# A change to a kernel

A Trainium2 kernel in raw Bass. Each change is traced through the code before it is run; then its result is given, and at the end why.

## The inputs

From the reference program:

~~~python
kernel_name = 'mk_seq_preln_d1_jaxref_r8_412ad1'
_drawn_inputs = setup_inputs
def setup_inputs(seed: int=0):
    np.random.seed(seed)
    _w = jnp.asarray
    def _L0_attn_setup():
        import jax, jax.numpy as jnp
        import numpy as np
        HIDDEN = 256
        N_HEADS = 16
        HEAD_DIM = HIDDEN // N_HEADS
        def rotate_half(x):
            x1, x2 = jnp.split(x, 2, axis=-1)
            return jnp.concatenate([-x2, x1], axis=-1)
        key = jax.random.key(seed)
        k0, k1, k2, k3, k4 = jax.random.split(key, 5)
        B, S = (1, 256)
        scale = 1.0 / np.sqrt(HIDDEN)
        return {'hidden_states': jax.random.normal(k0, (B, S, HIDDEN), dtype=jnp.float32), 'Wq': jax.random.normal(k1, (HIDDEN, HIDDEN), dtype=jnp.float32) * scale, 'Wk': jax.random.normal(k2, (HIDDEN, HIDDEN), dtype=jnp.float32) * scale, 'Wv': jax.random.normal(k3, (HIDDEN, HIDDEN), dtype=jnp.float32) * scale, 'Wo': jax.random.normal(k4, (HIDDEN, HIDDEN), dtype=jnp.float32) * scale, 'gate': jnp.zeros((1, N_HEADS, 1, 1), dtype=jnp.float32)}
    _L0_attn_in = _L0_attn_setup()
    def _L0_ffn_setup():
        import jax, jax.numpy as jnp
        import numpy as np
        B, S, H, F, E, K = (2, 128, 256, 688, 8, 2)
        key = jax.random.key(seed)
        k0, k1, k2, k3, k4 = jax.random.split(key, 5)
        x = jax.random.normal(k0, (B, S, H), dtype=jnp.float32)
        router_w = jax.random.normal(k1, (E, H), dtype=jnp.float32) * 0.02
        gate_w = jax.random.normal(k2, (E, F, H), dtype=jnp.float32) * 0.02
        up_w = jax.random.normal(k3, (E, F, H), dtype=jnp.float32) * 0.02
        down_w = jax.random.normal(k4, (E, H, F), dtype=jnp.float32) * 0.02
        return {'x': x, 'router_w': router_w, 'gate_w': gate_w, 'up_w': up_w, 'down_w': down_w}
    _L0_ffn_in = _L0_ffn_setup()
    _d = {'L0_attn_hidden_states': _L0_attn_in['hidden_states'], 'L0_attn_Wq': _L0_attn_in['Wq'], 'L0_attn_Wk': _L0_attn_in['Wk'], 'L0_attn_Wv': _L0_attn_in['Wv'], 'L0_attn_Wo': _L0_attn_in['Wo'], 'L0_attn_gate': _L0_attn_in['gate'], 'L0_ffn_router_w': _L0_ffn_in['router_w'], 'L0_ffn_gate_w': _L0_ffn_in['gate_w'], 'L0_ffn_up_w': _L0_ffn_in['up_w'], 'L0_ffn_down_w': _L0_ffn_in['down_w']}
    _x0 = _d['L0_attn_hidden_states']
    _d['L0_attn_hidden_states'] = jax.random.normal(jax.random.fold_in(jax.random.key(seed), 1), (1, 1024, 256), dtype=_x0.dtype)
    del _x0
    return _d
def setup_inputs(seed=0):
    import zlib
    import numpy as np
    out = dict(_drawn_inputs(seed))
    spreads = {'L0_attn_gate': (0.0, 0.8)}
    factors = {'L0_ffn_router_w': 3.276,
     'L0_ffn_gate_w': 2.879,
     'L0_ffn_up_w': 2.855,
     'L0_ffn_down_w': 2.86}
    for name, (base, spread) in spreads.items():
        noise = np.random.default_rng([zlib.crc32(name.encode()), seed]).standard_normal(out[name].shape)
        drawn = base * np.exp(spread * noise) if base else spread * noise
        out[name] = jnp.asarray(drawn.astype(out[name].dtype))
    for name, factor in factors.items():
        out[name] = (out[name] * factor).astype(out[name].dtype)
    return out
~~~

## The kernel

This version passes the check below. Parts that the changes do not touch are left out, as marked.

~~~python
import math
from contextlib import ExitStack
import concourse.bass as bass
from concourse import mybir
from concourse.alu_op_type import AluOpType as ALU
import numpy as np
ACT = mybir.ActivationFunctionType
F32, BF16, U32, I32 = mybir.dt.float32, mybir.dt.bfloat16, mybir.dt.uint32, mybir.dt.int32
AX = mybir.AxisListType
P = 128
T, H, NH = 1024, 256, 16
HD = H // NH
TT, HB = T // P, H // P
HALF = T // 2
E, F, K = 8, 688, 2
FB = [P, P, P, P, 88, 88]
FO = [sum(FB[:i]) for i in range(len(FB))]
FN = F // 2
UR = 32
PER = P // UR
CAP = 2 * P + UR
ENDS = 2
TILES = ([("A", e) for e in range(E - ENDS)] + [("M", m) for m in range(E // PER)] + [("B", e) for e in range(E)]
         + [("A", e) for e in range(E - ENDS, E)])
NT = len(TILES)
DIRECT = NT - ENDS
MORE = (T - CAP + P - 1) // P
NMORE = 16
NSLOT = (E * T) + P
ROW = H + 3
EPS = 1e-5
NQ = NH // 4
UNITS = 2 * NQ
STEPS = 32
GROUPS = 6
QPART = [0, 0, 1, 1, 0, 2]
KPART = [0, 1, 0, 1, 2, 0]
SROWS = GROUPS * HD
LEAD = 44
PEEL = 11
MINUS_ONES = float(np.array(0xBF80BF80, np.uint32).view(np.float32))
C_ID, C_MASK, C_TRI, C_LTI, C_J, C_IOTA = 0, 128, 256, 384, 448, 456
C_COUNT = C_IOTA + E
C_PAD = C_COUNT + NMORE
C_TOK = C_PAD + 1
C_LIST = C_TOK + TT
NCONST = C_LIST + E
def constants():
    c = np.zeros((P, NCONST), np.float32)
    p = np.arange(P)
    c[:, C_ID:C_ID + P] = np.eye(P)
    c[:, C_MASK:C_MASK + P] = p[:, None] // HD == p[None] // HD
    c[:, C_TRI:C_TRI + P] = p[:, None] < p[None]
    e = np.arange(E)
    c[:, C_LTI:C_LTI + E * E] = (e[None] <= e[:, None]).reshape(-1)
    c[:, C_J:C_J + MORE] = CAP + np.arange(MORE) * P
    c[:, C_IOTA:C_IOTA + E] = e
    c[:, C_COUNT:C_COUNT + NMORE] = np.arange(NMORE)
    c[:, C_PAD] = T + p
    c[:, C_TOK:C_TOK + TT] = np.arange(TT) * P + p[:, None]
    c[:, C_LIST:C_LIST + E] = e * T
    inv_freq = np.float32(1) / np.float32(10000) ** (np.arange(0, H, 2, dtype=np.float32) / np.float32(H))
    angle = inv_freq[:, None] * np.arange(T, dtype=np.float32)[None]
    return c, np.stack([np.cos(angle), np.sin(angle)], 1).astype(np.float32)
def block_kernel(nc, x_d, w_d, rope_d, const_d, gate_d, router_d, gu_d, dn_d, out_d):
    ctx = ExitStack()
    with ctx:
        WORDS = 53200
        mem = ctx.enter_context(nc.sbuf_tensor("mem", [P, WORDS], F32))
        psum = ctx.enter_context(nc.psum_tensor("psum", [P, 8, 512], F32))
        def words(at, *shape, dt=F32, parts=P):
            n = int(np.prod(shape))
            v = mem[0:parts, at:at + (n if dt != BF16 else n // 2)]
            if dt != F32:
                v = v.bitcast(dt)
            names = "abcd"[:len(shape)]
            if len(shape) > 1:
                v = v.rearrange(f"p ({' '.join(names)}) -> p {' '.join(names)}",
                                **dict(zip(names, shape)))
            return v
        G = 0
        gu = words(G, E, HB, 2 * F)
        xn = words(G, TT, H)
        kfeat_tok = words(G, TT, H)
        xnT = words(G + 2048, HB, T)
        qfeat = words(G + 2048, HB, T)
        rope = words(G + 4096, 2, T)
        relu = words(G + 4096, HB, T)
        wqkv = words(G + 6144, 3, HB, H)
        kT = words(G + 7680, HB, T)
        qT = words(G + 9728, HB, T)
        parts = words(G + 11776, 2, 3, HB, T, dt=BF16)
        tmp = words(G + 17920, 4, HALF)
        kfeat = words(G + 19968, HB, T)
        late = G + (E - 1) * HB * 2 * F
        osb = words(late, 2, HALF)
        combT = words(late + 1024, HB, HALF)
        xn2T = words(late + 1024, HB, HALF)
        A = E * HB * 2 * F
        dn = words(A, len(FB), E, H)
        kst = words(A, NQ, 4, T, dt=BF16)
        qst = words(A + 8192, 4, 4, HALF, dt=BF16)
        max_ones = mem[SROWS:SROWS + 2, A:A + 2 * NQ * T]
        prob = words(A + 12288, 8, HALF)
        resid = words(A + 12288, 2, HB, HALF)
        tmp_odd = words(A + 14336, 4, HALF)
        at = [A + 16384]
        def keep(*shape, dt=F32, parts=P):
            n = int(np.prod(shape))
            n = n if dt != BF16 else (n + 1) // 2
            v = words(at[0], *shape, dt=dt, parts=parts)
            at[0] += n
            return v
        x = keep(TT, H)
        b_v = at[0]
        v = keep(TT, HB, P + 8)
        vst = keep(2, TT, 4, 32)
        lin = keep(TT, H)
        b_end = at[0]
        comb = keep(4, H)
        wo = keep(HB, H)
        const = keep(NCONST)
        xn2 = keep(4, K, ROW)
        state = keep(HB, P + 8)
        stat = keep(TT, 6)
        mv = keep(TT, 2)
        rstd = keep(TT)
# ... lines 128 to 165 left out
        tau = keep(NMORE, E)
        tau_n = keep(NMORE, E)
        delta = keep(E)
        ex_f = keep(NMORE)
        ex_n = keep(NMORE)
        ex_r = keep(NMORE)
        ex_i = keep(NMORE, dt=I32)
        row_i = keep(NMORE, dt=I32)
        more_f = keep(1)
        more_i = keep(2, dt=I32)
        meta = keep(2, 3)
        off = keep(3)
        weight_y = keep(NT + 1)
        token_y = keep(NT + 1, K, dt=U32)
        assert at[0] <= WORDS, at[0]
        at[0] = b_v
        xg = keep(2, ROW)
        xgT = keep(2, HB, P)
        act_g = keep(2, F)
        hid = keep(2, F)
        hidT = keep(2, len(FB), P)
        yt = keep(3, H)
        assert at[0] <= b_end, at[0] - b_end
        ident = const[:, C_ID:C_ID + P]
        parts_d = nc.dram_tensor("parts_d", [2, 3, H, T], BF16).ap()
        xg_d = nc.dram_tensor("xg_d", [NSLOT, ROW], F32).ap()
        sum_d = nc.dram_tensor("sum_d", [T + P, H], F32).ap()
        def sem(name):
            return ctx.enter_context(nc.semaphore(name))
        x_in = [sem(f"x_in{i}") for i in range(4)]
        w_in = [sem(f"w_in{i}") for i in range(3)]
        rope_in, ident_in, const_in, gate_in, wo_in, router_in = (sem(n) for n in
            ("rope_in", "ident_in", "const_in", "gate_in", "wo_in", "router_in"))
        ones_set, kst_set, xg_set, xg_filled = (sem(n) for n in ("ones_set", "kst_set", "xg_set", "xg_filled"))
        dve_step = sem("dve_step")
        var_ready, rstd_ready, xn_ready, xnT_ps, xnT_ready = (sem(n) for n in
            ("var_ready", "rstd_ready", "xn_ready", "xnT_ps", "xnT_ready"))
        qk_ps, rope_mul, rope_ready = sem("qk_ps"), sem("rope_mul"), sem("rope_ready")
        hi_ready, res_ready, mid_ready, lo_ready = (sem(n) for n in ("hi_ready", "res_ready", "mid_ready", "lo_ready"))
        part_out = [[sem(f"part_out{i}_{s}") for s in range(3)] for i in range(4)]
        v_ps, v_ready = sem("v_ps"), sem("v_ready")
        neg_ready, relu_ready, nexp_ready, feat_ready = (sem(n) for n in
            ("neg_ready", "relu_ready", "nexp_ready", "feat_ready"))
# ... lines 209 to 216 left out
        oT_ps, oT_read = sem("oT_ps"), sem("oT_read")
        combT_ps, combT_ready, wo_ps, x2_ready, xn2_ready, xn2T_ps, xn2T_ready = (sem(n) for n in
            ("combT_ps", "combT_ready", "wo_ps", "x2_ready", "xn2_ready", "xn2T_ps", "xn2T_ready"))
        lg_ps, lg_read, top_ready, pexp_ready, chosen_ready, rank_ps = (sem(n) for n in
            ("lg_ps", "lg_read", "top_ready", "pexp_ready", "chosen_ready", "rank_ps"))
# ... lines 222 to 229 left out
        xgT_ps, xgT_ready, gu_ps, silu_ready, hid_ready = (sem(n) for n in
            ("xgT_ps", "xgT_ready", "gu_ps", "silu_ready", "hid_ready"))
        hidT_ps, hidT_ready, y_ps, y_ready, y_added = (sem(n) for n in
            ("hidT_ps", "hidT_ready", "y_ps", "y_ready", "y_added"))
        out_done = sem("out_done")
        QK_IDX = [(0, 0), (0, 1), (1, 0), (1, 1)]
# ... lines 236 to 240 left out
        ALL = STEPS * UNITS
        def attention(eng, steps):
            for t in range(PEEL):
                steps(0, t)
            with eng.Fori(0, NQ // 2) as i:
                for t in range(PEEL, 2 * STEPS + PEEL):
                    steps(i, t)
            for t in range(PEEL, NQ * STEPS):
                steps(NQ // 2, t)
        LW = P + 8
        LIN = [list(range(g, min(g + 3, HB * TT))) for g in range(0, HB * TT, 3)]
        LIN_BANK = [4, 5, 6, 7, 6, 7]
        LIN_STEP = [29, 31, 33, 39, 41, 43]
        def bank(hf, idx):
            return (4, 6, 5, 4, 6, 7, 6, 6)[idx] if hf else 7
        TAIL = ALL - LEAD + 4
        LAST = STEPS * (UNITS - 1)
        FIRST_X = ALL - 14
        TURN, RETURN = 9, 15
        def has_seven(n):
            u, r = n // STEPS, n % STEPS
            return n >= PEEL and n < NQ * STEPS + TURN - 2 and (r >= RETURN or r < TURN - 2)
# ... lines 263 to 266 left out
        def score_bank(n, t):
            if isinstance(n, int):
                return n % 4 if n >= TAIL else RING[n]
            assert all(RING[k + t] == RING[t + 2 * STEPS] for k in range(0, NQ // 2 * 2 * STEPS, 2 * STEPS)), t
            return RING[t]
        def steps_back(n, t):
            at = n if isinstance(n, int) else t + 2 * STEPS
            d = next((d for d in range(1, at + 1) if RING[at - d] == RING[at]), None)
            return None if d is None or RING[at] == 7 and d > 5 else d
        def last_in_seven(n, t):
            at = n if isinstance(n, int) else t + 2 * STEPS
            return n - next(d for d in range(at) if at - d < TAIL and RING[at - d] == 7)
        POST = {NQ * STEPS + n: w for n, w in {
# ... lines 280 to 286 left out
        SIDE = {NQ * STEPS + n: w for n, w in {
# ... lines 288 to 293 left out
        def shared(t):
            return TILES[t][0] == "M"
        def experts(t):
            kind, e = TILES[t]
            return range(PER * e, PER * e + PER) if kind == "M" else (e,)
        def loads(t):
            return sum(PER if shared(n) else 1 for n in range(t % 2, t + 1, 2))
        def adds(t):
            return sum(K if shared(n) else 1 for n in range(t + 1))
        def needs(t):
            return E if any(E - 1 in experts(n) for n in range(t + 1)) else E - 1
        def place(i, t):
            return 2 * i + t // STEPS, t % STEPS, 2 * STEPS * i + t
        block = ctx.enter_context(nc.Block())
        @block.sync
        def _(sp):
# ... lines 310 to 317 left out
            def parts_out(i):
                w, hf = QK_IDX[i]
                for s, ready in enumerate((hi_ready, mid_ready, lo_ready)):
                    sp.wait_ge(ready, i + 1)
                    sp.dma_start(pv[w, s][:, :, cols(hf)], parts[:, w, s, :, cols(hf)]).then_inc(part_out[i][s], 16)
            def k_stack(qd, done):
                for g in range(GROUPS):
                    src = parts_d[0, KPART[g]].rearrange("(q j r) t -> q r j t", j=4, r=HD)[qd]
                    sp.dma_start(kst[g * HD:(g + 1) * HD, qd], src).then_inc(done, 16)
            def q_stack(qd, hf, sl, groups=range(GROUPS)):
                for g in groups:
                    src = parts_d[1, QPART[g]].rearrange("(q j r) t -> q r j t", j=4, r=HD)[qd]
                    sp.dma_start(qst[g * HD:(g + 1) * HD, sl], src[:, :, cols(hf)]).then_inc(q_in, 16)
            def max_rows(u, sl):
                sp.wait_ge(mT_ready, u + 1)
                dst = qst[SROWS:SROWS + 2, sl].rearrange("p j (k b q) -> p (j k) b q", b=4, q=32)
                for b in range(4):
                    sp.dma_start(dst[:, :, b], mT[32 * b:32 * b + 32]).then_inc(mrow_in, 16)
# ... lines 336 to 362 left out
            def start_sum(hf):
                sp.wait_ge(x2_ready, 2 * hf + 2)
                sp.dma_start(sum_d[hf * HALF:(hf + 1) * HALF].rearrange("(n p) h -> p n h", p=P),
                             x[:, 4 * hf:4 * hf + 4]).then_inc(sum_init, 16)
            def load_xg(t):
                kind, e = TILES[t]
                if kind == "M":
                    for j in range(PER):
                        row = (PER * e + j) * T + 2 * P
                        sp.dma_start(xg[UR * j:UR * j + UR, t % 2], xg_d[row:row + UR, :]).then_inc(xg_in[t % 2], 16)
                else:
                    row = e * T + (P if kind == "B" else 0)
                    sp.dma_start(xg[:, t % 2], xg_d[row:row + P, :]).then_inc(xg_in[t % 2], 16)
# ... lines 376 to 388 left out
            def copy_out():
                sp.dma_start(out_v.rearrange("(p n) h -> p (n h)", p=P),
                             sum_d[0:T].rearrange("(p n) h -> p (n h)", p=P)).then_inc(out_done, 16)
            sp.wait_ge(y_added, 16 * adds(DIRECT - 1))
            copy_out()
            sp.wait_ge(more_ready, 2)
            some = sp.value_load(more_i[0:1, 0:1], min_val=0, max_val=1)
            more = sp.value_load(more_i[0:1, 1:2], min_val=0, max_val=NMORE)
            sp.wait_ge(out_done, 16)
            sp.wait_ge(y_added, 16 * adds(NT - 1))
            with sp.If(some):
                sp.wait_ge(more_again, 16 * ENDS)
                with sp.Fori(0, NMORE) as i:
                    with sp.If_lt(sp.to_reg(i), more):
# ... lines 403 to 409 left out
        def _(pool):
# ... lines 411 to 417 left out
            def reciprocal_root(c, n):
                pool.wait_ge(var_ready, n)
                nc.gpsimd.tensor_tensor(rstd[:, c], rstd[:, c], half_c[:, c], ALU.pow).then_inc(rstd_ready, 1)
            for g in range(4):
                reciprocal_root(slice(2 * g, 2 * g + 2), g + 1)
            for i, (w, hf) in enumerate(QK_IDX):
# ... lines 424 to 426 left out
                nc.gpsimd.tensor_tensor(o[:, 0, c], m[:, 0], m[:, 1], ALU.subtract)
                nc.gpsimd.tensor_tensor(o[:, 1, c], m[:, 2], m[:, 3], ALU.add).then_inc(rope_ready, 1)
            tv = tmp.rearrange("p (b h) c -> p b (h c)", b=HB)
            for i, dst in enumerate((kfeat, qfeat)):
                pool.wait_ge(relu_ready, i + 1)
                pool.wait_ge(nexp_ready, i + 1)
                if i == 1:
                    pool.wait_ge(v_ps, 4)
                nc.gpsimd.tensor_tensor(dst, relu, tv, ALU.add).then_inc(feat_ready, 1)
            def stage_v(u, sl, qd):
                c = qd % 2 * 4 * HD
                src = v[:, :, qd // 2, c:c + 4 * HD].rearrange("p n (j c) -> p n j c", c=HD)
                nc.gpsimd.tensor_copy(vst[:, sl, :, :, 0:HD], src).then_inc(v_staged, 1)
# ... lines 440 to 447 left out
            def fill(lo, hi):
                pool.dma_start(xg_d[lo:hi].rearrange("(n p) h -> p n h", p=P),
                               xn2[:, 0, 0:1].to_broadcast([P, (hi - lo) // P, ROW])).then_inc(xg_filled, 16)
            for e in range(E):
                for m in range(2):
# ... lines 453 to 455 left out
                    elif e < E - 1:
                        pool.dma_start(gu[:, e], gu_d[:, e]).then_inc(gu_in, 16)
                    else:
                        fill(E * T, NSLOT)
                if e in (2, 4, 6):
# ... lines 461 to 464 left out
            def scatter(hf):
                pool.wait_ge(slot_ready, hf + 1)
                for n in range(4):
                    for k in range(K):
                        pool.indirect_dma_start(
                            out=xg_d, out_offset=bass.IndirectOffsetOnAxis(ap=slot[:, hf, k, n:n + 1], axis=0),
                            in_=xn2[:, n, k], in_offset=None).then_inc(scattered[hf], 16)
            def second_exp(hf):
                pool.wait_ge(top_ready, hf + 1)
                nc.gpsimd.tensor_tensor(pw_e, e_base, pw_d, ALU.pow).then_inc(pexp_ready, 1)
            reciprocal_root(slice(0, 4), 5)
            for u in (UNITS - 2, UNITS - 1):
                pool.wait_ge(av_ps, 8 * (u - 1))
                stage_v(u, u % 2, u % NQ)
                if u == UNITS - 2:
                    second_exp(0)
            pool.wait_ge(xg_filled, 16 * (E + 1))
            scatter(0)
            def load_down(chunks):
                for c in chunks:
                    pool.dma_start(dn[0:FB[c], c], dn_d[FO[c]:FO[c] + FB[c]]).then_inc(dn_in, 16)
            def add_rows(t, k, to, done):
                pool.indirect_dma_start(
                    out=to, out_offset=bass.IndirectOffsetOnAxis(ap=token_y[:, t, k:k + 1], axis=0),
                    in_=yt[:, t % 3], in_offset=None, compute_op=ALU.add).then_inc(done, 16)
            def add_y(t):
                if t:
                    pool.wait_ge(y_added, 16 * adds(t - 1))
                if t == DIRECT:
                    pool.wait_ge(out_done, 16)
                pool.wait_ge(y_ready, t + 1)
                for k in range(K if shared(t) else 1):
                    if k:
                        pool.wait_ge(y_added, 16 * adds(t) - 16)
                    add_rows(t, k, sum_d if t < DIRECT else out_v, y_added)
            pool.wait_ge(sct_ps, LAST)
            load_down((0, 1, 2, 4))
            pool.wait_ge(sct_ps, ALL)
            load_down((3, 5))
            reciprocal_root(slice(4, 8), 6)
            second_exp(1)
            pool.wait_ge(lg_ps, 2)
            pool.dma_start(gu[:, E - 1], gu_d[:, E - 1]).then_inc(gu_in, 16)
            scatter(1)
            pool.wait_ge(sum_init, 48)
            for t in range(NT):
                add_y(t)
            pool.wait_ge(more_ready, 2)
            some = pool.value_load(more_i[0:1, 0:1], min_val=0, max_val=1)
            more = pool.value_load(more_i[0:1, 1:2], min_val=0, max_val=NMORE)
            with pool.If(some):
                pool.wait_ge(y_added, 16 * adds(NT - 1))
                for t in range(DIRECT, NT):
                    if t > DIRECT:
                        pool.wait_ge(more_again, 16 * (t - DIRECT))
                    add_rows(t, 0, sum_d, more_again)
                with pool.Fori(0, NMORE) as i:
                    with pool.If_lt(pool.to_reg(i), more):
                        pool.wait_ge(more_yt, i + 1)
                        pool.sem_inc(more_taken, 1)
                        add_rows(NT, 0, sum_d, more_added)
        @block.scalar
        def _(act):
# ... lines 528 to 532 left out
            act.wait_ge(gate_in, 16)
            nc.scalar.activation(gate_e, gate, ACT.Exp, scale=-1.0).then_inc(gexp_ready, 1)
            for hf in range(2):
                for b in range(HB):
# ... lines 537 to 553 left out
            for i in range(2):
                act.wait_ge(rope_mul, 4) if i == 0 else act.wait_ge(feat_ready, 1)
                nc.scalar.activation(relu, (kT, qT)[i], ACT.Relu).then_inc(relu_ready, 1)
                act.wait_ge(neg_ready, i + 1)
# ... lines 558 to 563 left out
            def turned_copy(hf, n):
                if n < 2:
                    act.wait_ge(combT_ps, 2 * hf + n + 1)
                    nc.scalar.copy(combT[:, n], psum[:, bank(hf, n)]).then_inc(combT_ready, 1)
                else:
                    act.wait_ge(xn2T_ps, 2 * hf + n - 1)
                    nc.scalar.copy(xn2T[:, n - 2], psum[:, bank(hf, n + 2)]).then_inc(xn2T_ready, 1)
            def osb_copy(u, par):
                act.wait_ge(av_ps, 8 * u + 8)
                nc.scalar.copy(osb[:, par], psum[:, 6]).then_inc(osb_ready, 1)
            def steps(i, t):
                u, r, n = place(i, t)
                if t % 4 == 0 and t >= 8:
                    act.wait_ge(av_ps, 16 * i + t // 4 - 1)
                act.wait_ge(sct_ps, n + 1)
                nc.scalar.activation(prob[:, t % 8], psum[:, score_bank(n, t)], ACT.Exp,
                                     scale=HD ** -0.5).then_inc(exp_ready, 1)
                if r == 3 and t > 3:
                    osb_copy(u - 1, (t // STEPS - 1) % 2)
                if isinstance(n, int) and n in POST:
                    hf, f, k = POST[n]
                    if f == "copy":
                        turned_copy(hf, k)
            attention(act, steps)
            osb_copy(UNITS - 1, 1)
            turned_copy(1, 1)
            def silu(par):
                return nc.scalar.activation(act_g[:, par].rearrange("p (b c) -> p b c", b=2), psum[:, 0:2, 0:FN], ACT.Silu)
            def weigh(t):
                return nc.scalar.activation(yt[:, t % 3], psum[:, 6, 0:H], ACT.Copy, scale=weight_y[:, t:t + 1])
            def tile_silu(t):
                act.wait_ge(gu_ps, t + 1)
                silu(t % 2).then_inc(silu_ready, 1)
            def tile_weigh(t):
                if t > 2:
                    act.wait_ge(y_added, 16 * adds(t - 3))
                act.wait_ge(y_ps, t + 1)
                weigh(t).then_inc(y_ready, 1)
            tile_silu(0)
            tile_silu(1)
            turned_copy(1, 2)
            turned_copy(1, 3)
            tile_silu(2)
            tile_weigh(0)
            tile_weigh(1)
            for t in range(3, NT):
                tile_silu(t)
                tile_weigh(t - 1)
            tile_weigh(NT - 1)
            act.wait_ge(more_ready, 2)
            some = act.value_load(more_i[0:1, 0:1], min_val=0, max_val=1)
            more = act.value_load(more_i[0:1, 1:2], min_val=0, max_val=NMORE)
            with act.If(some):
                with act.Fori(0, NMORE) as i:
                    with act.If_lt(act.to_reg(i), more):
                        act.wait_ge(more_gu, i + 1)
                        silu(0).then_inc(more_silu, 1)
                        act.wait_ge(more_y, i + 1)
                        weigh(NT).then_inc(more_yt, 1)
        @block.vector
        def _(dve):
            V = nc.vector
            chain = [0]
            def link(ins):
                chain[0] += 1
                ins.then_inc(dve_step, 1)
                dve.wait_ge(dve_step, chain[0])
            def spreads(lo, hi):
                for n in range(lo, hi):
                    ins = V.bn_aggr(mv[:, n], stat[:, n])
                link(ins)
                V.tensor_scalar(rstd[:, lo:hi], mv[:, lo:hi, 1], EPS, None, ALU.add).then_inc(var_ready, 1)
            def normalise(i):
                dve.wait_ge(rstd_ready, i + 1)
                for n in (2 * i, 2 * i + 1):
                    V.tensor_scalar(xn[:, n], x[:, n], mv[:, n, 0:1], rstd[:, n:n + 1],
                                    ALU.subtract, ALU.mult).then_inc(xn_ready, 1)
# ... lines 641 to 664 left out
            def split(i):
                w, hf = QK_IDX[i]
                dve.wait_ge(hi_ready, i + 1)
                V.tensor_tensor(resid[:, i % 2], (kT, qT)[w][:, :, cols(hf)], parts[:, w, 0, :, cols(hf)],
                                ALU.subtract).then_inc(res_ready, 1)
                dve.wait_ge(mid_ready, i + 1)
                V.tensor_tensor(parts[:, w, 2, :, cols(hf)], resid[:, i % 2], parts[:, w, 1, :, cols(hf)],
                                ALU.subtract).then_inc(lo_ready, 1)
# ... lines 673 to 700 left out
            def minimum(i):
                dve.wait_ge(rope_ready, 4)
                if i == 1:
                    dve.wait_ge(feat_ready, 1)
                V.tensor_scalar(tv, (kT, qT)[i], 0.0, None, ALU.min).then_inc(neg_ready, 1)
            def mask_state():
                dve.wait_ge(st_ps, 4)
                src = psum[:, 4, 0:HB * LW].rearrange("p (b c) -> p b c", b=HB)
                mask = const[:, C_MASK:C_MASK + P]
                V.tensor_tensor(state[:, :, 0:P], src[:, :, 0:P], mask.unsqueeze(1).to_broadcast([P, HB, P]), ALU.mult)
                V.tensor_tensor(state[:, :, P:], src[:, :, P:], mask[:, 0:P:HD].unsqueeze(1).to_broadcast([P, HB, 8]),
                                ALU.mult).then_inc(st_ready, 1)
            def lin_scale(j):
                g0, m = LIN[j][0], len(LIN[j])
                dve.wait_ge(lin_ps, j + 1)
                src = psum[:, LIN_BANK[j], 0:m * LW].rearrange("p (g c) -> p g c", g=m)
                link(V.reciprocal(lin_r[:, 0:m], src[:, :, P:]))
                g = gate_2.rearrange("p a (b h) -> p (a b) h", h=8)[:, g0 % HB:g0 % HB + m]
                link(V.tensor_tensor(lin_g[:, 0:m], lin_r[:, 0:m], g, ALU.mult))
                V.tensor_tensor(lin.rearrange("p n (b h c) -> p (n b) h c", b=HB, c=HD)[:, g0:g0 + m],
                                src[:, :, 0:P].rearrange("p g (h c) -> p g h c", c=HD),
                                lin_g[:, 0:m].unsqueeze(3).to_broadcast([P, m, 8, HD]), ALU.mult).then_inc(lin_ready, 1)
# ... lines 723 to 732 left out
            def mix(u, qd, hf):
# ... lines 734 to 744 left out
                src = lin[:, 4 * hf:4 * hf + 4].rearrange("p n (q c) -> p q n c", q=NQ)[:, qd]
                V.tensor_tensor(dst, dst, src, ALU.add).then_inc(oT_read, 1)
            def add_x(hf, n):
                dve.wait_ge(wo_ps, 2 * hf + n + 1)
                c = slice(4 * hf + 2 * n, 4 * hf + 2 * n + 2)
                V.tensor_tensor(x[:, c], x[:, c], psum[:, bank(hf, 2 + n)].rearrange("p (n c) -> p n c", n=2),
                                ALU.add).then_inc(x2_ready, 1)
            def second_stats(hf, n, last=False):
                dve.wait_ge(x2_ready, 2 * hf + n // 2 + 1)
                ins = V.bn_stats(stat[:, 4 * hf + n], x[:, 4 * hf + n])
                if last:
                    link(ins)
            def second_norm(hf, k, n):
                if k == n == 0:
                    dve.wait_ge(rstd_ready, 5 + hf)
                    if hf:
                        dve.wait_ge(scattered[0], 16 * K * 4)
                    else:
                        dve.wait_ge(xg_filled, 16 * (E + 1))
                m = 4 * hf + n
                V.tensor_scalar(xn2[:, n, k, 0:H], x[:, m], mv[:, m, 0:1], rstd[:, m:m + 1],
                                ALU.subtract, ALU.mult).then_inc(xn2_ready, 1)
            def best(hf):
                dve.wait_ge(lg_ps, hf + 1)
                V.tensor_copy(lg, psum[:, bank(hf, 6), 0:4 * E].rearrange("p (n e) -> p n e", e=E)).then_inc(lg_read, 1)
                dve.wait_ge(lg_read, hf + 1)
                for n in range(4):
                    ins = V.max(top[:, n], lg[:, n])
                link(ins)
                V.tensor_tensor(pw_d, top[:, :, 1], top[:, :, 0], ALU.subtract).then_inc(top_ready, 1)
            def best_index():
                for n in range(4):
                    ins = V.max_index(topi[:, n], top[:, n], lg[:, n])
                link(ins)
            def choose(hf):
                link(V.tensor_copy(topf, topi[:, :, 0:K]))
                iota = const[:, C_IOTA:C_IOTA + E].unsqueeze(1).to_broadcast([P, 4, E])
                for k in range(K):
                    ins = V.tensor_tensor(onehot[:, k], topf[:, :, k:k + 1].to_broadcast([P, 4, E]), iota, ALU.is_equal)
                link(ins)
                V.tensor_tensor(chosen[:, 4 * hf:4 * hf + 4], onehot[:, 0], onehot[:, 1], ALU.add).then_inc(chosen_ready, 1)
            def row_weights(hf):
                dve.wait_ge(pexp_ready, hf + 1)
                link(V.tensor_scalar(pw_s, pw_e, 1.0, None, ALU.add))
                link(V.reciprocal(xn2[:, :, 0, H], pw_s))
                V.tensor_tensor(xn2[:, :, 1, H], xn2[:, :, 0, H], pw_e, ALU.mult)
                for k in range(K):
                    V.tensor_copy(xn2[:, :, k, H + 1], const[:, C_TOK + 4 * hf:C_TOK + 4 * hf + 4])
                    V.memset(xn2[:, :, k, H + 2], float(k))
            def positions(hf):
                dve.wait_ge(rank_ps, hf + 1)
                V.tensor_copy(cnt, psum[:, bank(hf, 7), 4 * E:5 * E])
                first = base_1 if hf else const[:, C_LIST:C_LIST + E]
                link(V.tensor_tensor(pos, psum[:, bank(hf, 7), 0:4 * E].rearrange("p (n e) -> p n e", e=E),
                                     first.unsqueeze(1).to_broadcast([P, 4, E]), ALU.add))
                for k in range(K):
                    ins = V.tensor_tensor(sel[:, k], onehot[:, k], pos, ALU.mult)
                link(ins)
            def slots(hf):
                link(V.tensor_reduce(slot_f, sel, AX.X, ALU.add))
                V.tensor_copy(slot[:, hf], slot_f).then_inc(slot_ready, 1)
            def second_base():
                link(V.tensor_scalar(low, cnt, float(P), None, ALU.max))
                link(V.tensor_tensor(base_1, low, const[:, C_LIST:C_LIST + E], ALU.add))
# ... lines 809 to 840 left out
            def turned_x(par):
                return V.tensor_copy(xgT[:, par], psum[:, 7, 0:HB * P].rearrange("p (b c) -> p b c", b=HB))
            def xgT_copy(t):
                dve.wait_ge(xgT_ps, t + 1)
                V.tensor_copy(meta[:, t % 2], xg[:, t % 2, H:ROW])
                turned_x(t % 2).then_inc(xgT_ready, 1)
            def times(par):
                return V.tensor_tensor(hid[:, par].rearrange("p (b c) -> p b c", b=2),
                                       act_g[:, par].rearrange("p (b c) -> p b c", b=2), psum[:, 2:4, 0:FN], ALU.mult)
            def hidden(t):
                dve.wait_ge(silu_ready, t + 1)
                times(t % 2).then_inc(hid_ready, 1)
            def turned_hidden(par):
                V.tensor_copy(hidT[:, par, 0:4], psum[:, 4].rearrange("p (c t) -> p c t", c=4))
                return V.tensor_copy(hidT[0:FB[4], par, 4:6], psum[0:FB[4], 5, 0:2 * P].rearrange("p (c t) -> p c t", c=2))
            def hidT_copy(t):
                dve.wait_ge(hidT_ps, t + 1)
                turned_hidden(t % 2).then_inc(hidT_ready, 1)
            def take_meta(t):
                dve.wait_ge(xgT_ready, t + 1)
                m = meta[:, t % 2]
                V.tensor_copy(weight_y[:, t:t + 1], m[:, 0:1])
                if shared(t):
                    pad = const[:, C_PAD:C_PAD + 1]
                    link(V.tensor_tensor(off[:, K:], m[:, 1:2], pad, ALU.subtract))
                    for k in range(K):
                        ins = V.scalar_tensor_tensor(out=off[:, k:k + 1], in0=m[:, 2:3], scalar=float(k), in1=off[:, K:],
                                                     op0=ALU.is_equal, op1=ALU.mult)
                    link(ins)
                    V.tensor_tensor(token_y[:, t], off[:, 0:K], pad.to_broadcast([P, K]), ALU.add)
                elif t >= DIRECT:
                    link(V.tensor_scalar(off[:, 0:1], m[:, 1:2], float(T), -float(HALF), ALU.is_ge, ALU.mult))
                    V.tensor_tensor(token_y[:, t, 0:1], off[:, 0:1], m[:, 1:2], ALU.add)
                else:
                    V.tensor_copy(token_y[:, t, 0:1], m[:, 1:2])
            attention(dve, steps)
            mix(UNITS - 1, NQ - 1, 1)
            xgT_copy(1)
            take_meta(1)
            for k in range(2):
                add_x(1, k)
                for n in (2 * k, 2 * k + 1):
                    second_stats(1, n, last=n == 3)
            spreads(4, 8)
            xgT_copy(2)
            hidden(0)
            for k in range(K):
                for n in range(4):
                    second_norm(1, k, n)
            hidT_copy(0)
            hidden(1)
            best(1)
            best_index()
            choose(1)
            row_weights(1)
            positions(1)
            slots(1)
            xgT_copy(3)
            hidT_copy(1)
            take_meta(2)
            hidden(2)
            hidT_copy(2)
            link(V.tensor_tensor(rows, low, cnt, ALU.add))
            link(V.tensor_tensor(cmp_j, rows.unsqueeze(2).to_broadcast([P, E, MORE]),
                                 const[:, C_J:C_J + MORE].unsqueeze(1).to_broadcast([P, E, MORE]), ALU.is_gt))
            link(V.tensor_reduce(tiles, cmp_j, AX.X, ALU.add))
            V.tensor_scalar(delta, tiles, -1.0, float(T // P), ALU.mult, ALU.add)
            link(V.tensor_tensor(cmp, tiles.unsqueeze(1).to_broadcast([P, E, E]),
                                 const[:, C_LTI:C_LTI + E * E].rearrange("p (e j) -> p e j", e=E), ALU.mult))
            link(V.tensor_reduce(cum, cmp, AX.X, ALU.add))
            V.tensor_scalar(more_i[:, 0:1], cum[:, E - 1:E], 1.0, None, ALU.min)
            V.tensor_copy(more_i[:, 1:2], cum[:, E - 1:E])
            count = const[:, C_COUNT:C_COUNT + NMORE]
            link(V.tensor_tensor(tau, cum.unsqueeze(1).to_broadcast([P, NMORE, E]),
                                 count.unsqueeze(2).to_broadcast([P, NMORE, E]), ALU.is_le))
            V.tensor_reduce(ex_f, tau, AX.X, ALU.add)
            link(V.tensor_tensor(tau_n, tau, delta.unsqueeze(1).to_broadcast([P, NMORE, E]), ALU.mult))
            link(V.tensor_reduce(ex_n, tau_n, AX.X, ALU.add))
            V.tensor_scalar(ex_i, ex_f, float(E - 1), None, ALU.min).then_inc(more_ready, 1)
            link(V.tensor_tensor(ex_r, ex_n, count, ALU.add))
            link(V.tensor_scalar(ex_n, ex_r, float(P), float(CAP), ALU.mult, ALU.add))
            V.tensor_scalar(row_i, ex_n, float(E * T), None, ALU.min).then_inc(more_ready, 1)
            for t in range(3, NT):
                take_meta(t)
                if t + 1 < NT:
                    xgT_copy(t + 1)
                hidden(t)
# ... lines 928 to 943 left out
        def _(pe):
            def mm(*a, **k):
                return nc.tensor.matmul(*a, **k)
# ... lines 947 to 972 left out
            def lin_turn(b, g):
                pe.wait_ge(feat_ready, 1)
                pe.wait_ge(rope_mul, 4)
                for n in range(4):
                    ins = nc.tensor.transpose(psum[:, 4 + 2 * b + g, n * P:(n + 1) * P],
                                              kfeat[:, b, (4 * g + n) * P:(4 * g + n + 1) * P], ident)
                ins.then_inc(kft_ps, 1)
            def lin_state(b, g):
                pe.wait_ge(kft_ready, 2 * b + g + 1)
                pe.wait_ge(ones_set, 2)
                for n in range(4 * g, 4 * g + 4):
                    ins = mm(psum[:, 4, b * LW:(b + 1) * LW], kfeat_tok[:, n, b * P:(b + 1) * P], v[:, n, b],
                             start=(n == 0), stop=(n == TT - 1))
                ins.then_inc(st_ps, 1)
            def lin_out(j):
                if j == 0:
                    pe.wait_ge(feat_ready, 2)
                    pe.wait_ge(st_ready, 1)
                if j > 3:
                    pe.wait_ge(lin_ready, j - 1)
                for k, g in enumerate(LIN[j]):
                    n, b = g // HB, g % HB
                    ins = mm(psum[:, LIN_BANK[j], k * LW:(k + 1) * LW], qfeat[:, b, n * P:(n + 1) * P],
                             state[:, b], start=True, stop=True)
                ins.then_inc(lin_ps, 1)
# ... lines 998 to 1028 left out
            def product(i, g):
                u, kb = 2 * i + g // 8, g % 8
                pe.wait_ge(exp_ready, 2 * STEPS * i + 4 * g + 4)
                if kb == 0:
                    if g:
                        pe.wait_ge(osb_ready, u)
                    pe.wait_ge(v_staged, u + 1)
                for j in range(4):
                    ins = mm(psum[32 * j:32 * j + 32, 6], vst[:, g // 8 % 2, kb, j], prob[:, (4 * g + j) % 8],
                             start=(kb == 0), stop=(kb == 7), skip_group_check=True)
                ins.then_inc(av_ps, 1)
            def turn_o(u, par, scores=None):
                pe.wait_ge(osb_ready, u + 1)
                if isinstance(u, int) and u == UNITS - 1:
# ... lines 1043 to 1045 left out
                if isinstance(u, int) and u == NQ:
                    pe.wait_ge(x2_ready, 2)
                if isinstance(u, int) and u == NQ + 1:
                    pe.wait_ge(slot_ready, 1)
# ... lines 1050 to 1052 left out
            def project(hf, k, blocks):
                for n in range(2):
                    for b in blocks:
                        ins = mm(psum[:, bank(hf, 2 + k), n * H:(n + 1) * H],
                                 combT[:, b, (2 * k + n) * P:(2 * k + n + 1) * P], wo[:, b],
                                 start=(n == b == 0), stop=(b == HB - 1), skip_group_check=True)
                return ins
            def post(hf, f, k):
                if f == "combT":
                    if hf:
                        pe.wait_ge(oT_read, 4 * (NQ + 2 * k + 2))
                        pe.wait_ge(exp_ready, TAIL)
                    else:
                        pe.wait_ge(oT_read, 4 * NQ)
                        if k:
                            pe.wait_ge(combT_ready, 1)
                    for n in range(4):
                        ins = nc.tensor.transpose(psum[:, bank(hf, k), n * P:(n + 1) * P],
                                                  comb[:, n, k * P:(k + 1) * P], ident)
                    ins.then_inc(combT_ps, 1)
                if f == "wo":
                    blocks = range(HB) if not hf else (0,)
                    pe.wait_ge(combT_ready, 2 * hf + len(blocks))
                    pe.wait_ge(wo_in, 16)
                    if k and not hf:
                        pe.wait_ge(x2_ready, 1)
                    ins = project(hf, k, blocks)
                    if not hf:
                        ins.then_inc(wo_ps, 1)
                if f == "xn2T":
                    b = k - 2
                    pe.wait_ge(xn2_ready, 8 * hf + 4)
                    if not hf:
                        pe.wait_ge(xn2T_ready, 1) if b else pe.wait_ge(oT_read, 4 * (NQ + 1))
                    for n in range(4):
                        ins = nc.tensor.transpose(psum[:, bank(hf, 4 + b), n * P:(n + 1) * P],
                                                  xn2[:, n, 0, b * P:(b + 1) * P], ident)
                    ins.then_inc(xn2T_ps, 1)
                if f == "logits":
                    pe.wait_ge(xn2T_ready, 2 * hf + 2)
                    pe.wait_ge(router_in, 16)
                    for n in range(4):
                        for b in range(HB):
                            ins = mm(psum[:, bank(hf, 6), n * E:(n + 1) * E], xn2T[:, b, n * P:(n + 1) * P],
                                     router[:, b], start=(b == 0), stop=(b == HB - 1))
                    ins.then_inc(lg_ps, 1)
                if f == "rank":
                    pe.wait_ge(chosen_ready, hf + 1)
                    o = psum[:, bank(hf, 7), 0:4 * E]
                    c = chosen[:, 4 * hf:4 * hf + 4].rearrange("p n e -> p (n e)")
                    mm(o, tri_b, c, start=True, stop=False)
                    for n in range(3):
                        ins = mm(o[:, (n + 1) * E:].rearrange("p (n e) -> p n e", e=E), ones_b,
                                 chosen[:, 4 * hf + n:4 * hf + n + 1].to_broadcast([P, 3 - n, E]), start=False,
                                 stop=(n == 2))
                    o = psum[:, bank(hf, 7), 4 * E:5 * E]
                    for n in range(4):
                        ins = mm(o, ones_b, chosen[:, 4 * hf + n], start=(n == 0), stop=(n == 3))
                    ins.then_inc(rank_ps, 1)
# ... lines 1112 to 1141 left out
            def columns(par, es, chunks):
                for c in chunks:
                    for b in range(HB):
                        for j, e in enumerate(es):
                            r = slice(0, P) if len(es) == 1 else slice(UR * j, UR * j + UR)
                            ins = mm(psum[r, c, 0:FN], xgT[:, par, b, r], gu[:, e, b, c * FN:(c + 1) * FN],
                                     start=(b == 0), stop=(b == HB - 1), skip_group_check=len(es) > 1)
                return ins
            def gate_up(t, chunks=range(4)):
                if 0 in chunks:
                    pe.wait_ge(xgT_ready, t + 1)
                    pe.wait_ge(gu_in, 16 * needs(t))
                if t and 2 in chunks:
                    pe.wait_ge(hid_ready, t)
                elif t:
                    pe.wait_ge(silu_ready, t)
                ins = columns(t % 2, experts(t), chunks)
                if 3 in chunks:
                    ins.then_inc(gu_ps, 1)
            def turned(par):
                for b in range(HB):
                    ins = nc.tensor.transpose(psum[:, 7, b * P:(b + 1) * P], xg[:, par, b * P:(b + 1) * P], ident)
                return ins
            def turn_x(t):
                pe.wait_ge(xg_in[t % 2], 16 * loads(t))
                if t:
                    pe.wait_ge(xgT_ready, t)
                turned(t % 2).then_inc(xgT_ps, 1)
            def hidden_turned(par):
                for c, (o, n) in enumerate(zip(FO, FB)):
                    ins = nc.tensor.transpose(psum[0:n, 4 + c // 4, (c % 4) * P:(c % 4 + 1) * P],
                                              hid[:, par, o:o + n], ident)
                return ins
            def turn_hidden(t):
                pe.wait_ge(hid_ready, t + 1)
                if t:
                    pe.wait_ge(hidT_ready, t)
                hidden_turned(t % 2).then_inc(hidT_ps, 1)
            def products(par, es):
                for c, n in enumerate(FB):
                    for j, e in enumerate(es):
                        r = slice(0, P) if len(es) == 1 else slice(UR * j, UR * j + UR)
                        ins = mm(psum[r, 6, 0:H], hidT[0:n, par, c, r], dn[0:n, c, e], start=(c == 0),
                                 stop=(c == len(FB) - 1), skip_group_check=len(es) > 1)
                return ins
            def down(t):
                pe.wait_ge(hidT_ready, t + 1)
                if t:
                    pe.wait_ge(y_ready, t)
                products(t % 2, experts(t)).then_inc(y_ps, 1)
            attention(pe, steps)
            pe.wait_ge(exp_ready, ALL - 3)
            gate_up(0, (0,))
            product(NQ // 2, NQ * STEPS // 4 - 1)
            gate_up(0, (1,))
            turn_o(UNITS - 1, 1)
            gate_up(0, (2, 3))
            post(1, "combT", 1)
            turn_x(1)
            pe.wait_ge(combT_ready, 4)
            for k in range(2):
                project(1, k, (1,)).then_inc(wo_ps, 1)
            gate_up(1, (0, 1))
            turn_x(2)
            gate_up(1, (2, 3))
            post(1, "xn2T", 2)
            pe.wait_ge(xgT_ready, 3)
            post(1, "xn2T", 3)
            turn_hidden(0)
            gate_up(2, (0, 1))
            post(1, "logits", 0)
            gate_up(2, (2, 3))
            post(1, "rank", 0)
            turn_x(3)
            turn_hidden(1)
            pe.wait_ge(dn_in, 16 * len(FB))
            pe.wait_ge(slot_ready, 2)
            down(0)
            turn_hidden(2)
            down(1)
            for t in range(3, NT):
                gate_up(t)
                if t + 1 < NT:
                    turn_x(t + 1)
                down(t - 1)
                turn_hidden(t)
            down(NT - 1)
            pe.wait_ge(more_ready, 2)
            some = pe.value_load(more_i[0:1, 0:1], min_val=0, max_val=1)
            more = pe.value_load(more_i[0:1, 1:2], min_val=0, max_val=NMORE)
# ... lines 1232 to 1243 left out
def kernel(**inputs):
# ... lines 1245 to 1263 left out
    args = [nc.dram_tensor(n, a.shape, mybir.dt.from_np(a.dtype), kind="ExternalInput").ap()
            for n, a in arrays.items()]
    args.append(nc.dram_tensor("out", [1, T, H], F32, kind="ExternalOutput").ap())
# ... lines 1267 to 1269 left out
~~~

## The check

Each version is built for the chip and then run in the instruction-level simulator with its race detector on. The run must end, and the outputs must be finite and agree with the reference within bounds. A version can fail by a data race, a semaphore race, a deadlock, NaN or inf, wrong values, a read of memory that it has not written, or a refusal by the build. The simulator fills memory that was never written with NaN and refuses most reads of bytes that still belong to an earlier tile.

## Change 1, to the kernel above

~~~diff
--- before.py
+++ after.py
@@ -19,11 +19,12 @@
 UR = 32
 PER = P // UR
 CAP = 2 * P + UR
-ENDS = 2
+ENDS = 3
 TILES = ([("A", e) for e in range(E - ENDS)] + [("M", m) for m in range(E // PER)] + [("B", e) for e in range(E)]
          + [("A", e) for e in range(E - ENDS, E)])
 NT = len(TILES)
 DIRECT = NT - ENDS
+NY = 4
 MORE = (T - CAP + P - 1) // P
 NMORE = 16
 NSLOT = (E * T) + P
@@ -103,6 +104,7 @@
         max_ones = mem[SROWS:SROWS + 2, A:A + 2 * NQ * T]
         prob = words(A + 12288, 8, HALF)
         resid = words(A + 12288, 2, HB, HALF)
+        yt = words(A + 12288, NY + 1, H)
         tmp_odd = words(A + 14336, 4, HALF)
         at = [A + 16384]
         def keep(*shape, dt=F32, parts=P):
@@ -184,7 +186,6 @@
         act_g = keep(2, F)
         hid = keep(2, F)
         hidT = keep(2, len(FB), P)
-        yt = keep(3, H)
         assert at[0] <= b_end, at[0] - b_end
         ident = const[:, C_ID:C_ID + P]
         parts_d = nc.dram_tensor("parts_d", [2, 3, H, T], BF16).ap()
@@ -486,7 +487,7 @@
             def add_rows(t, k, to, done):
                 pool.indirect_dma_start(
                     out=to, out_offset=bass.IndirectOffsetOnAxis(ap=token_y[:, t, k:k + 1], axis=0),
-                    in_=yt[:, t % 3], in_offset=None, compute_op=ALU.add).then_inc(done, 16)
+                    in_=yt[:, t % NY if t < NT else NY], in_offset=None, compute_op=ALU.add).then_inc(done, 16)
             def add_y(t):
                 if t:
                     pool.wait_ge(y_added, 16 * adds(t - 1))
@@ -590,13 +591,13 @@
             def silu(par):
                 return nc.scalar.activation(act_g[:, par].rearrange("p (b c) -> p b c", b=2), psum[:, 0:2, 0:FN], ACT.Silu)
             def weigh(t):
-                return nc.scalar.activation(yt[:, t % 3], psum[:, 6, 0:H], ACT.Copy, scale=weight_y[:, t:t + 1])
+                return nc.scalar.activation(yt[:, t % NY if t < NT else NY], psum[:, 6, 0:H], ACT.Copy, scale=weight_y[:, t:t + 1])
             def tile_silu(t):
                 act.wait_ge(gu_ps, t + 1)
                 silu(t % 2).then_inc(silu_ready, 1)
             def tile_weigh(t):
-                if t > 2:
-                    act.wait_ge(y_added, 16 * adds(t - 3))
+                if t >= NY:
+                    act.wait_ge(y_added, 16 * adds(t - NY))
                 act.wait_ge(y_ps, t + 1)
                 weigh(t).then_inc(y_ready, 1)
             tile_silu(0)
@@ -881,13 +882,15 @@
                 add_x(1, k)
                 for n in (2 * k, 2 * k + 1):
                     second_stats(1, n, last=n == 3)
+                if k == 0:
+                    hidden(0)
             spreads(4, 8)
             xgT_copy(2)
-            hidden(0)
-            for k in range(K):
-                for n in range(4):
-                    second_norm(1, k, n)
+            for n in range(4):
+                second_norm(1, 0, n)
             hidT_copy(0)
+            for n in range(4):
+                second_norm(1, 1, n)
             hidden(1)
             best(1)
             best_index()
@@ -1204,10 +1207,10 @@
             gate_up(1, (0, 1))
             turn_x(2)
             gate_up(1, (2, 3))
+            turn_hidden(0)
             post(1, "xn2T", 2)
             pe.wait_ge(xgT_ready, 3)
             post(1, "xn2T", 3)
-            turn_hidden(0)
             gate_up(2, (0, 1))
             post(1, "logits", 0)
             gate_up(2, (2, 3))
~~~

### Trace

1. The hunks, in order.
   - `ENDS` goes 2 to 3, which alters `TILES`, `DIRECT`, and some values of `adds`, `loads`, `needs`. `NY = 4` is new.
   - `yt` moves from `keep(3, H)` to `words(A + 12288, NY + 1, H)`, over `prob` and `resid`.
   - `add_rows` and `weigh` index `yt` by `t % NY`, or `NY` for the extra tiles. `tile_weigh` waits on `y_added` for tile t-4.
   - Vector: `hidden(0)` moves between `add_x(1, 0)` and `add_x(1, 1)`. `second_norm(1, 1, n)` moves after `hidT_copy(0)`.
   - Tensor: `turn_hidden(0)` moves ahead of `post(1, "xn2T", 2)`. It writes PSUM banks 4 and 5.

2. Tile list. A 0..4 take t = 0..4, M take t = 5, 6, B take t = 7..14, and A 5..7 take t = 15..17. `NT` is still 18 and `DIRECT` is 15. `adds(4)` = 5, `adds(5)` = 7, `adds(6)` = 9, `adds(14)` = 17, `adds(17)` = 20. `loads(5)` = 1+1+4 = 6 and `loads(6)` = 1+1+1+4 = 7, matching four 32-row loads per M tile. `needs(6)` becomes E, because M 1 holds expert 7. Its `gu_in` increment comes after `pe` has posted `lg_ps` 2, long before `gate_up(6)`, so no cycle arises.

3. Does the third direct tile break the output path? The queue `sp` waits for `y_added` 16*17 before `copy_out`. `add_y(15)` waits for `y_added` 16*17 and for `out_done` 16. `take_meta(15)` goes through `elif t >= DIRECT`, so a pad token T+p becomes 512+p, inside the output. The A tiles hold first-half tokens below 512, so no index repeats. For the extra work, the pool re-adds t = 15, 16, 17 with `more_again` waits of 16 and 32 between them, and `sp` waits for 16*3. This is consistent. The load order of `xg` and its wait for the second scatter are in left-out lines.

4. Does the new `yt` collide? `dn` is 6*8*256 = 12288 words and ends exactly at A+12288. `yt` takes 5*256 = 1280 words, to A+13568, below A+16384 where `keep` begins. It lies over `prob` slots 0, 1 and part of 2. The last reader of `prob` is `product(NQ // 2, NQ * STEPS // 4 - 1)`, before `down(0)` on `pe`. `tile_weigh(0)` waits for `y_ps` 1, and the Trainium skill's TensorE page states that matmuls start and complete in program order. The writer of `prob` is the scalar engine itself, and `product` waited for its `exp_ready`. Closed.

5. Slot reuse in `yt`. Tile 4 writes slot 0 after `y_added` 16*adds(0) = 16; tile 17 writes slot 1 after 16*adds(13), which covers tile 13. Each `add_y` waits for all earlier adds, so a count cannot be met by a later DMA. The direct tiles use slots 3, 0, 1 and the extra tiles slot 4, so the re-adds read data that `weigh(NT)` does not overwrite.

6. Can the moved `hidden(0)` start and finish? It waits for `silu_ready` 1. `tile_silu(0)` follows `turned_copy(1, 1)`, which needs `combT_ps` 4, and waits for `gu_ps` 1. `pe` posts both before `project(1, k, (1,))`. `add_x(1, 0)`, ahead of `hidden(0)`, waits for `wo_ps` 3. No cycle. It reads banks 2 and 3, and `gate_up(1, (2, 3))` waits for `hid_ready` 1 before writing them.

7. What was in banks 4 and 5 when `turn_hidden(0)` now runs? For hf = 1, `bank` reads `(4, 6, 5, 4, 6, 7, 6, 6)[idx]`. `project(1, 0, ...)` uses `bank(1, 2)` = 5 and `project(1, 1, ...)` uses `bank(1, 3)` = 4. The readers are `add_x(1, 0)` on bank 5 and `add_x(1, 1)` on bank 4, through `psum[:, bank(hf, 2 + n)]`. `hidden_turned` writes `psum[0:n, 4 + c // 4, ...]`: chunks 0..3 fill all 512 columns of bank 4, and chunks 4, 5 go to bank 5.

8. Which wait holds `turn_hidden(0)` behind `add_x(1, 1)`? Its own wait is `pe.wait_ge(hid_ready, t + 1)`, value 1, and `if t:` skips the `hidT_ready` wait. The vector order is now `add_x(1, 0)`, two statistics, `hidden(0)`, `add_x(1, 1)`. So `hid_ready` can reach 1 before `add_x(1, 1)` is issued. Bank 5 is covered by this semaphore and bank 4 is not.

9. Could another wait on `pe` cover bank 4? After the projects come `gate_up(1, (0, 1))` with `xgT_ready` 2, `gu_in` and `silu_ready` 1; `turn_x(2)` with `xg_in` and `xgT_ready` 2; and `gate_up(1, (2, 3))` with `hid_ready` 1. `xgT_ready` 2 comes from `xgT_copy(1)`, before both `add_x(1, k)`. `silu_ready` 1 comes from the scalar queue, which has no dependence on `add_x(1, 1)`. The load of `xg` for tile 2 is partly in left-out lines, but what it must have is slot 0 freed by tile 0, which is earlier than either `add_x`. None of the printed waits names `x2_ready` 4.

10. The old order closed this twice. `hidden(0)` followed both `add_x` calls, and `turn_hidden(0)` stood behind `pe.wait_ge(xn2_ready, 8 * hf + 4)` and `xgT_ready` 3. Now both of those follow it. The matmuls of `gate_up(1, (2, 3))` delay the transposes somewhat, so the read may often finish first, but elapsed time is no order. The Trainium skill's PSUM page says a TensorE write and a VectorE read in one bank and quadrant collide without arbitration.

11. Remaining moves. `second_norm(1, 1, n)` writes only `xn2[:, n, 1]`; `post(1, "xn2T", 2)` waits for `xn2_ready` 12, the first four of this half, which are the k = 0 rows it reads. `hidT_copy(0)` waits for `hidT_ps` 1, and `turn_hidden(0)` needs only `hid_ready` 1, so this does not lock. `scatter(1)` waits for `slot_ready` 2, after all the norms.

12. Forecast. The tile renumbering, the new `yt` home and its slots hold on the printed lines. The transposes into bank 4 by `turn_hidden(0)` have no order against the read of bank 4 by `add_x(1, 1)`. The missing edge exists on every schedule, so the race detector should report a data race first; wrong values would only be its consequence.

Verdict before the run: it fails with a data race (chance of passing: 4 in 100).

### Result

The version failed with a data race.

~~~text
PsumBankConflict: PSUM bank conflict (core 0): PE WRITE(psum) and the earlier DVE READ(psum) both use PSUM bank 4, partitions 0-31, and nothing orders them: the earlier instruction is DVE instruction #330 and engine PE is only synchronized with DVE instructions through #329.
Prior Instruction I-2219 : DVE TensorTensor wait:S[wo_ps]>=4 out=[dt.float32@mem_set+39936:[[53200, 128], [1, 512]]] in=[dt.float32@mem_set+39936:[[53200, 128], [1, 512]], dt.float32@psum_set+2048:[[4096, 128], [1, 512]]] op=AluOpType.add  update:S[x2_ready]++1
Current Instruction I-4731 :  PE Matmult wait:S[hid_ready]>=1 out=[dt.float32@psum_set+2048:[[4096, 128], [1, 128]]] in=[dt.float32@mem_set+48256:[[53200, 128], [1, 128]], dt.float32@mem_set+42854:[[53200, 128], [1, 128]]] start_tensor_calc=True stop_tensor_calc=True is_transpose=True tile_size=(128, 128) tile_position=(0, 0) 
~~~

## Trying a fix

Step 8 found it: DVE #330, waiting on `wo_ps` 4, is `add_x(1, 1)` reading bank 4, while `turn_hidden(0)` waits only on `hid_ready` 1, which covers DVE through #329. PE needs `x2_ready` 4 first. That keeps both moved calls; bank 5 is already covered by `hid_ready`.

~~~diff
--- before.py
+++ after.py
@@ -1208,4 +1208,5 @@
             turn_x(2)
             gate_up(1, (2, 3))
+            pe.wait_ge(x2_ready, 4)
             turn_hidden(0)
             post(1, "xn2T", 2)
~~~

The fourth `x2_ready` increment comes from `add_x(1, 1)`, so its bank 4 read ends before the transposes. That call needs `silu_ready` 1 and `wo_ps` 4, both served by earlier `pe` work, so no cycle arises. `xn2T` uses banks 6 and 7 behind its old waits, and `yt` fits over the dead `prob`. The remaining risk is a left-out line on `xg` loads that may not follow `ENDS = 3`; it is likely written in terms of `TILES`. Chance of passing: 86 in 100.

The patched version passed the check.

The pass confirms that `pe.wait_ge(x2_ready, 4)` cures the fault, on the simulator; the patched version was not run on a chip. It keeps every move of the change and gives up only an overlap of `turn_hidden(0)` with `add_x(1, 1)`. The forecast's remark on the `xg` loads guessed at left-out lines; the run supports it without showing them. No hunk was tested alone.

## Why change 1 failed

The Trainium skill's PSUM page decides the case: two engines on one bank and quadrant need an order, whichever columns they touch. Before the change, that order came from `hidden(0)` standing after both `add_x` calls, and again from `xn2_ready` 12 and `xgT_ready` 3 ahead of `turn_hidden(0)`. The page says hardware does not arbitrate, raises an error and can return wrong data, so a run on a chip could go wrong too when the two overlap. It could also go wrong without an overlap: transposes that land before the read replace the sums that `add_x(1, 1)` has yet to take.

The trace in hindsight. Step 8 decided it; steps 7, 9 and 10 supply the bank numbers and rule out the other waits. The patched version settles the rest together, for the simulator: the third direct tile, the tile counts, `yt` over `prob` with five slots, and the moved `second_norm` calls stand there unchanged and pass. The extra work under `some`, on which steps 3 and 5 also rest, runs only when an expert's rows pass the fixed tiles. Nothing printed shows that the checked inputs take that branch, so the pass may not have tested it. Step 3's load order for `xg` and step 9's remark on the load for tile 2 rested on left-out lines, which the pass does not show.

To carry over. When an instruction that posts a semaphore is moved ahead of other work on its engine, or an instruction that waits on it is moved ahead of other waits, list every PSUM bank that the waiting instructions touch. For each, find the wait that covers the last access by another engine.
